# Two gated cross-attention layers, each followed by a mixture-of-experts feed-forward

A Trainium2 kernel in raw Bass, and a series of changes to it. Each change is traced through the code, then its result is given.

The 64 sequences are handled as 16 groups of `NB = 4`, and each group passes through the stages N, L0A, L0B, F0, L1 and F1. `run_stages` makes every engine walk a `FIRST` list, a 14-trip `LOOP` and a `LAST` list, which overlap the stages of neighbouring groups. TensorE writes matmul and transpose results into four `PA` banks, which ScalarE drains, and into three `PD` banks and `PM`, which VectorE drains, while GpSimd does elementwise work and the sync engine issues DMAs. Apart from the one-off use of `PM` that `bias1_full` announces, each bank use is a numbered job: `a_full`, `d_full` and `m_full` announce a filled bank, and `a_done`, `d_done` and `m_done` announce a drained one. `At` turns a stage-local job number into the running semaphore count from the `RAISED` totals.

## The inputs

The reference program's inputs, by name, type and shape:

~~~text
x: float32 [64, 128, 128]
ctx_1024: float32 [64, 120, 128]
mask_BxS2_if1: int32 [64, 120]
g_xattn: float32 [2]
g_ffn: float32 [2]
L0_xattn_ln_gamma: float32 [128]
L0_xattn_ln_beta: float32 [128]
L0_xattn_W_in: float32 [128, 1024]
L0_xattn_W_out: float32 [1024, 128]
L0_xattn_b_out: float32 [128]
L0_ffn_Wg_s: float32 [256, 128]
L0_ffn_Wu_s: float32 [256, 128]
L0_ffn_Wd_s: float32 [128, 256]
L0_ffn_Wg: float32 [8, 256, 128]
L0_ffn_Wu: float32 [8, 256, 128]
L0_ffn_Wd: float32 [8, 128, 256]
L0_ffn_Wr: float32 [8, 128]
L0_ffn_rb: float32 [8]
L1_xattn_Wq: float32 [128, 1024]
L1_xattn_bq: float32 [1024]
L1_xattn_Wk: float32 [128, 1024]
L1_xattn_bk: float32 [1024]
L1_xattn_Wv: float32 [128, 1024]
L1_xattn_bv: float32 [1024]
L1_xattn_Wo: float32 [1024, 128]
L1_xattn_bo: float32 [128]
L1_ffn_gate_w: float32 [8, 128]
L1_ffn_correction_bias: float32 [8]
L1_ffn_Wg: float32 [8, 128, 64]
L1_ffn_Wu: float32 [8, 128, 64]
L1_ffn_Wd: float32 [8, 64, 128]
L1_ffn_Wg_s: float32 [128, 64]
L1_ffn_Wu_s: float32 [128, 64]
L1_ffn_Wd_s: float32 [64, 128]
~~~

## The kernel

This version passes the check below. Parts that the changes do not touch are left out, as marked.

~~~python
from contextlib import ExitStack
import concourse.bass as bass
from concourse import mybir
F32 = mybir.dt.float32
I32 = mybir.dt.int32
ALU = mybir.AluOpType
ACT = mybir.ActivationFunctionType
AX_X = mybir.AxisListType.X
B, S, D = 64, 128, 128
SC = 120
H, DH = 16, 64
HD = H * DH
MT = HD // 128
NB = 4
G = B // NB
T = NB * S
TC = NB * SC
E = 8
I0 = 256
U0 = E + 1
U1 = E // 2 + 1
LN_EPS = 1e-5
COS_EPS = 1e-8
HALF_LOG_COS_EPS = -9.210340371976182
NORM2_MIN = 1e-19
MASKED = -1e30
ROUTE_SCALE = 2.5
HB = 4
BLK = NB * H // HB
A_BANKS, D_BANKS = 4, 3
RING = 4
A_JOBS = {"N": 0, "L0A": 2 + MT + 2 * NB, "L0B": 0, "L1": 2 + 2 * MT + BLK + 2 * NB, "F0": 1 + 2 * U0, "F1": 1 + U1}
D_JOBS = {"N": 0, "L0A": 2 * NB + 1, "L0B": BLK + 2 * NB, "L1": 2 * NB + BLK, "F0": 2 * U0 + U0, "F1": U1 + 2 * (U1 - 1) + 1}
M_JOBS = {"N": 0, "L0A": 1, "L0B": 1, "L1": 1, "F0": 1, "F1": 1}
LN1 = {"stat": NB, "aggr": NB, "rstd": 2}
RAISED = {
# ... lines 37 to 46 left out
FIRST = [("N", 0), ("L0A", 0), ("L0B", 0), ("N", 1), ("F0", 0), ("L0A", 1)]
LOOP = [("L0B", 1), ("L1", 0), ("N", 2), ("F0", 1), ("L0A", 2), ("F1", 0)]
LAST = [("L0B", 1), ("L1", 0), ("F0", 1), ("F1", 0), ("L1", 1), ("F1", 1)]
TRIPS = G - 2
def raised(stages, sem):
    return sum(RAISED[s].get(sem, 0) for s, _ in stages)
class At:
    def __init__(self, section, index, t):
        self.section, self.index, self.t = section, index, t
    def __call__(self, sem, k=0):
        if self.section is FIRST:
            return raised(FIRST[: self.index], sem) + k
        if self.section is LOOP:
            each = raised(LOOP, sem)
            n = raised(FIRST, sem) + raised(LOOP[: self.index], sem) + k
            return self.t * each + n if each else n
        return raised(FIRST, sem) + TRIPS * raised(LOOP, sem) + raised(LAST[: self.index], sem) + k
def run_stages(eng, programs):
    for n, (stage, d) in enumerate(FIRST):
        programs[stage](d, At(FIRST, n, 0))
    with eng.Fori(0, TRIPS) as t:
        for n, (stage, d) in enumerate(LOOP):
            programs[stage](t + d, At(LOOP, n, t))
    for n, (stage, d) in enumerate(LAST):
        programs[stage](TRIPS + d, At(LAST, n, 0))
def nothing(g, at):
    pass
def s_job(n):
    return n + sum(1 for k in range(2 * NB) if 2 * k + 3 < n)
def av_job(k):
    return min(2 * k + 4, BLK) + k
T_LAG, AV_LAG = 4, 6
def t_job(n):
    return 2 + 2 * MT + n + sum(1 for k in range(2 * NB) if 2 * k + 1 + AV_LAG - 1 < n + T_LAG)
def ot_job(k):
    return 2 + 2 * MT + min(2 * k + AV_LAG - T_LAG + 1, BLK) + k
def u0_job(u, half):
    return half if u == 0 else 2 + 3 * (u - 1) + half
def y0_job(u):
    return 3 * u + 4 if u < U0 - 1 else 3 * u + 2
def u1_job(u):
    return (0, 1)[u] if u < 2 else 3 * u - 3
def y1_job(u, part=0):
    if u == 0:
        return 2
    return (3 * u + 1 if u < U1 - 1 else 3 * u) + part
def flamingo_kernel(nc, x, ctx_in, mask, g_xattn, g_ffn, ln_gamma, ln_beta, w_in, w_out, b_out,
                    w0g, w0u, w0d, w0r, r0b, wq, bq, wk, bk, wv, bv, wo, bo,
                    w1r, c1b, w1g, w1u, w1d, w1gs, w1us, w1ds, out, scratch):
    with ExitStack() as ctx:
        def sb(name, shape, dt=F32):
            return ctx.enter_context(nc.sbuf_tensor(name, shape, dt))
        def sem(name):
            return ctx.enter_context(nc.semaphore(name))
# ... lines 101 to 129 left out
        before4 = sb("before4", [128, E // 2, E // 2])
        eps4 = sb("eps4", [128, NB])
        minus_half = sb("minus_half", [128, NB])
        x_in = sb("x_in", [128, NB, D])
        c_in = sb("c_in", [SC, NB, D])
        c_raw = sb("c_raw", [SC, NB, D])
        mask_in = sb("mask_in", [128, TC], I32)
        maskb = sb("maskb", [128, NB, SC])
        x1 = sb("x1", [128, NB, D])
        x2 = sb("x2", [128, NB, D])
        x3 = sb("x3", [128, NB, D])
        y_out = sb("y_out", [128, NB, D])
        stats = sb("stats", [128, 2 * NB, 6])
        mv = sb("mv", [128, 2 * NB, 2])
        rst = sb("rst", [128, 10, NB])
        held = sb("held", [128, 1])
        xn = {k: sb(f"xn_{k}", [128, NB, D]) for k in ("L0A", "F0", "L1", "F1")}
        xT = sb("xT", [128, T])
        xTf = sb("xTf", [128, T])
        cT = sb("cT", [128, NB, SC])
        qT = sb("qT", [128, MT, T])
        kz = sb("kz", [128, NB, MT, 2, SC])
        v_sb = sb("v_sb", [SC, NB, HD])
        qsq = sb("qsq", [128, 2, T])
        n2 = sb("n2", [128, 2, NB * H])
        lg2 = sb("lg2", [128, 2, NB * H])
        rn0 = sb("rn0", [128, 2, NB * H])
        nw = sb("nw", [128, 2, NB * H])
        nw2 = sb("nw2", [128, 2, NB * H])
        qrow = sb("qrow", [128, 2, NB * H])
        qrowT = sb("qrowT", [128, 128])
        zk = sb("zk", [SC, NB * H])
        rkh = sb("rkh", [SC, NB * H])
        er = sb("er", [128, RING, HB * S])
        pT_hid = sb("pT_hid", [128, RING * HB * S])
        pT = pT_hid[0:SC, :].rearrange("p (r h q) -> p r h q", r=RING, h=HB)
        hid = pT_hid[:].rearrange("p (u r t) -> p u r t", u=2, r=2)
        ab = sb("ab", [128, 2, NB, S])
        oT = sb("oT", [128, 2, NB, S])
        rmx = sb("rmx", [128, RING, HB])
        rsm = sb("rsm", [128, RING, HB])
        rrc = sb("rrc", [128, RING, HB])
        vsq = sb("vsq", [SC, HD])
        sg = oT[:].rearrange("p a b q -> p a (b q)")
        lgt = sb("lgt", [128, NB, E])
        gth = sb("gth", [128, NB, E])
        prob = sb("prob", [128, NB, E])
        biased = sb("biased", [128, NB, E])
        gsum = sb("gsum", [128, NB, E // 2])
        gsel = sb("gsel", [128, NB, E // 2])
        choice = sb("choice", [128, NB, E])
        cmp_a = sb("cmp_a", [128, NB, E, E])
        cmp_b = sb("cmp_b", [128, NB, E, E])
        rank = sb("rank", [128, NB, E])
        wsel = sb("wsel", [128, NB, E])
        wsum = sb("wsum", [128, NB])
        wrec = sb("wrec", [128, NB])
        cw0 = sb("cw0", [128, NB, E])
        cw1 = sb("cw1", [128, NB, E])
        PA = ctx.enter_context(nc.psum_tensor("PA", [128, A_BANKS, 512], F32))
        PD = ctx.enter_context(nc.psum_tensor("PD", [128, D_BANKS, 512], F32))
        PM = ctx.enter_context(nc.psum_tensor("PM", [128, 512], F32))
# ... lines 192 to 223 left out
        SMALL = [(gamma_sb[:], ln_gamma.rearrange("(p a) -> p a", a=1)), (beta_sb[:], ln_beta.rearrange("(p a) -> p a", a=1)),
# ... lines 225 to 231 left out
        N_SMALL = 16 * len(SMALL)
# ... lines 233 to 235 left out
        def _(sp):
            for dst, src in SMALL:
                sp.dma_start(dst, src).then_inc(w_small, 16)
            def s_n(g, at):
                if at.section is LOOP:
                    sp.wait_ge(res, at("res", -1))
                elif at.index:
                    sp.wait_ge(res, at("res"))
                sp.dma_start(x_in[:], x_g[g]).then_inc(x_loaded, 16)
                sp.dma_start(c_in[:], c_g[g]).then_inc(c_loaded, 16)
            def load_logs(g, n):
                sp.dma_start(er[0:SC, n % RING, :].rearrange("p (h q) -> p h q", h=HB),
                             scratch[g, n * HB:(n + 1) * HB, :].unsqueeze(0)
                             .broadcast_to([SC, HB, S])).then_inc(zq_loaded[n % RING], 16)
            def s_l0a(g, at):
                if at.section is FIRST and at.index == 1:
                    sp.dma_start(win_sb[:], w_in).then_inc(w_attn0, 16)
                    sp.dma_start(wout_sb[:], w_out).then_inc(w_attn0, 16)
                    sp.dma_start(w0g_sb[:], w0g).then_inc(w_ffn0, 16)
                    sp.dma_start(w0u_sb[:], w0u).then_inc(w_ffn0, 16)
# ... lines 256 to 271 left out
            def s_l0b(g, at):
                for k in range(2 * NB):
                    if k >= 2:
                        sp.wait_ge(d_done, at("d_done", av_job(k - 2) + 1))
                    rows = scratch[g, NB * H + k * 8:NB * H + k * 8 + 8, :].rearrange("(m r) q -> r m q", r=2)
                    for p in range(2):
                        sp.dma_start(ab[64 * p:64 * p + 64, k % 2, :, :],
                                     rows[p].unsqueeze(0).broadcast_to([64, NB, S])).then_inc(ab_loaded[k % 2], 16)
                    for n in (2 * k + RING, 2 * k + RING + 1):
                        if n < BLK:
                            sp.wait_ge(d_done, at("d_done", s_job(n - RING) + 1))
                            load_logs(g, n)
            def s_f0(g, at):
                if at.section is not FIRST:
                    sp.wait_ge(mask_ready, at("mask"))
                    sp.wait_ge(a_done, at("a_done"))
                sp.dma_start(c_raw[:], c_g[g]).then_inc(craw_loaded, 16)
                sp.dma_start(mask_in[:], mask_g[g].rearrange("(a n) -> a n", a=1).broadcast_to([128, TC])).then_inc(mask_loaded, 16)
            def s_f1(g, at):
                sp.wait_ge(d_done, at("d_done", D_JOBS["F1"]))
                sp.dma_start(out_g[g], y_out[:]).then_inc(out_written, 16)
# ... lines 293 to 295 left out
        N_CONST = 16
# ... lines 297 to 317 left out
            def rstd_of(at, k, n, src, dst, parts=128):
                pool.tensor_tensor(rst[0:parts, dst, :], src, eps4[0:parts, :], ALU.add).then_inc(rstd, 1)
                pool.wait_ge(rstd, at("rstd", k + 1))
                pool.tensor_tensor(rst[0:parts, dst, :], rst[0:parts, dst, :], minus_half[0:parts, :], ALU.pow).then_inc(rstd, 1)
# ... lines 322 to 334 left out
            def p_ln(at, slot):
                pool.wait_ge(aggr, at("aggr", NB))
                rstd_of(at, 0, 2, mv[:, 0:NB, 1], slot)
            def p_l0a(g, at):
                for m in range(MT):
                    pool.wait_ge(a_done, at("a_done", 2 + m + 1))
                    if m >= 2:
                        pool.wait_ge(a_full, at("a_full", 2 + m + 2))
                    pool.tensor_tensor(qsq[:, m % 2, :], qT[:, m, :], qT[:, m, :], ALU.mult).then_inc(qsq_ready, 1)
                pool.wait_ge(nrm, at("nrm", 7))
                pool.wait_ge(a_done, at("a_done", A_JOBS["L0A"]))
                for b in range(NB):
                    val = v_sb[:, b, :].rearrange("p (h d) -> p h d", h=H)
                    pool.tensor_tensor(val, val, rkh[:, b * H:(b + 1) * H].unsqueeze(2).broadcast_to([SC, H, DH]),
                                       ALU.mult).then_inc(vs_ready, 1)
            def p_l0b(g, at):
                pool.wait_ge(nrm, at("nrm"))
                for n in range(BLK):
                    pool.wait_ge(zq_loaded[n % RING], at("zq_in", 16 * (n // RING + 1)))
                    blk = er[0:SC, n % RING, :].rearrange("p (h q) -> p h q", h=HB)
                    pool.tensor_tensor(blk, blk, zk[:, n * HB:(n + 1) * HB].unsqueeze(2).broadcast_to([SC, HB, S]),
                                       ALU.add).then_inc(zadd, 1)
                p_ln(at, 5)
# ... lines 358 to 371 left out
            def p_f0(g, at):
                p_ln(at, 7)
            run_stages(pool, {"N": p_n, "L0A": p_l0a, "L0B": p_l0b, "L1": p_l1, "F0": p_f0, "F1": nothing})
        @block.scalar
        def _(act):
            act.wait_ge(w_small, N_SMALL)
            nc.scalar.activation(gates[:], gates_in[:], ACT.Tanh).then_inc(gated, 1)
            def bank(at, k):
                act.wait_ge(a_full, at("a_full", k + 1))
                return PA[:, k % A_BANKS, :]
            def a_l0a(g, at):
                nc.scalar.activation(xT[:], bank(at, 0), ACT.Identity, bias=beta_sb[:, 0:1],
                                     scale=gamma_sb[:, 0:1]).then_inc(a_done, 1)
                nc.scalar.activation(cT[:], bank(at, 1)[:, 0:TC].rearrange("p (b k) -> p b k", b=NB), ACT.Identity,
                                     bias=beta_sb[:, 0:1], scale=gamma_sb[:, 0:1]).then_inc(a_done, 1)
                def square(b):
                    act.wait_ge(d_done, at("d_done", 2 * b + 2))
                    if b >= 1:
                        act.wait_ge(kn2_ready, at("kn2", b))
                    nc.scalar.activation(vsq[:], v_sb[:, b, :], ACT.Square).then_inc(vsq_ready, 1)
                for m in range(MT):
                    nc.scalar.activation(qT[:, m, :], bank(at, 2 + m), ACT.Copy).then_inc(a_done, 1)
                    if m >= 3 and m % 2 == 1:
                        square((m - 3) // 2)
                square(NB - 1)
                for j in range(2 * NB):
                    b, t0 = j // 2, 4 * (j % 2)
                    src = bank(at, 2 + MT + j)[:, 0:4 * SC].rearrange("p (t k) -> p t k", t=4)
                    nc.scalar.activation(kz[0:64, b, t0:t0 + 4, 0, :], src[0:64], ACT.Copy)
                    nc.scalar.activation(kz[64:128, b, t0:t0 + 4, 1, :], src[64:128], ACT.Copy).then_inc(a_done, 1)
                act.wait_ge(nrm, at("nrm", 2))
                nc.scalar.activation(lg2[:], n2[:], ACT.Ln).then_inc(logs, 1)
                act.wait_ge(logs, at("logs", 1))
                nc.scalar.activation(rn0[:], lg2[:], ACT.Exp, scale=-0.5).then_inc(logs, 1)
            def a_l0b(g, at):
                for n in range(BLK):
                    act.wait_ge(zadd, at("zadd", n + 1))
                    nc.scalar.activation(er[0:SC, n % RING, :], er[0:SC, n % RING, :], ACT.Tanh).then_inc(tanh_ready, 1)
            def a_l1(g, at):
                act.wait_ge(w_small, N_SMALL)
                nc.scalar.activation(xT[:], bank(at, 0), ACT.Copy).then_inc(a_done, 1)
                nc.scalar.activation(cT[:], bank(at, 1)[:, 0:TC].rearrange("p (b k) -> p b k", b=NB),
                                     ACT.Copy).then_inc(a_done, 1)
                for m in range(MT):
                    nc.scalar.activation(qT[:, m, :], bank(at, 2 + 2 * m), ACT.Identity,
                                         bias=bq_sb[:, m:m + 1]).then_inc(a_done, 1)
                    src = bank(at, 3 + 2 * m)[:, 0:TC].rearrange("p (b k) -> p b k", b=NB)
                    nc.scalar.activation(kz[0:64, :, m, 0, :], src[0:64], ACT.Identity, bias=bk_sb[0:64, m:m + 1])
                    nc.scalar.activation(kz[64:128, :, m, 1, :], src[64:128], ACT.Identity,
                                         bias=bk_sb[64:128, m:m + 1]).then_inc(a_done, 1)
                for s in range(BLK + AV_LAG):
                    if 1 <= s <= BLK:
# ... lines 424 to 427 left out
                    if T_LAG <= s < BLK + T_LAG:
                        n = s - T_LAG
                        nc.scalar.activation(pT[:, n % RING, :, :], bank(at, t_job(n))[0:SC, :].rearrange(
                            "p (h q) -> p h q", h=HB), ACT.Copy).then_inc(a_done, 1)
                    if s >= AV_LAG and (s - AV_LAG) % 2 == 0:
                        k = (s - AV_LAG) // 2
                        nc.scalar.activation(oT[:, k % 2, :, :], bank(at, ot_job(k)).rearrange("p (m q) -> p m q", m=NB),
                                             ACT.Copy).then_inc(a_done, 1)
            def a_f0(g, at):
                nc.scalar.activation(xTf[:], bank(at, 0), ACT.Copy).then_inc(a_done, 1)
                act.wait_ge(m_done, at("m_done", 1))
                nc.scalar.activation(gth[:], lgt[:], ACT.Tanh, scale=0.5).then_inc(gate_ready, 1)
                for j in range(2 * U0):
                    if j >= 2:
                        act.wait_ge(d_done, at("d_done", u0_job((j - 2) // 2, j % 2) + 1))
                    nc.scalar.activation(sg[:, j % 2, :], bank(at, 1 + j), ACT.Silu).then_inc(a_done, 1)
            def a_f1(g, at):
                nc.scalar.activation(xTf[:], bank(at, 0), ACT.Copy).then_inc(a_done, 1)
                act.wait_ge(m_done, at("m_done", 1))
                nc.scalar.activation(gth[:], lgt[:], ACT.Tanh, scale=0.5).then_inc(gate_ready, 1)
                for j in range(U1):
                    if j >= 2:
                        act.wait_ge(d_done, at("d_done", u1_job(j - 2) + 1))
                    parts = 64 if j == 0 else 128
                    nc.scalar.activation(sg[0:parts, j % 2, :], bank(at, 1 + j)[0:parts, :], ACT.Silu).then_inc(a_done, 1)
            run_stages(act, {"N": nothing, "L0A": a_l0a, "L0B": a_l0b, "L1": a_l1, "F0": a_f0, "F1": a_f1})
        @block.vector
        def _(dve):
            dve.wait_ge(const, N_CONST)
            dve.wait_ge(gated, 1)
            dve.wait_ge(w_attn0, 32)
            nc.vector.tensor_scalar(wout_sb[:], wout_sb[:], gates[:, 0:1], 0.5, ALU.mult, ALU.mult).then_inc(scaled, 1)
            nc.vector.tensor_scalar(bias0_sb[:], bias0_sb[:], gates[:, 0:1], None, ALU.mult).then_inc(scaled, 1)
            nc.vector.tensor_scalar(bias1_sb[:], bias1_sb[:], gates[:, 1:2], None, ALU.mult).then_inc(scaled, 1)
            def scale_ffn0():
                dve.wait_ge(w_ffn0, 48)
                nc.vector.tensor_scalar(w0d_sb[:], w0d_sb[:], gates[:, 2:3], None, ALU.mult).then_inc(scaled, 1)
            def scale_rest():
                dve.wait_ge(w_attn1, 64)
                nc.vector.tensor_scalar(wo_sb[:], wo_sb[:], gates[:, 1:2], None, ALU.mult).then_inc(scaled, 1)
                for m in range(MT):
                    nc.vector.tensor_copy(oT[:].rearrange("p a b q -> p (a b) q")[:, m, :],
                                          bv_sb[:, m:m + 1].broadcast_to([128, 128])).then_inc(bvb, 1)
                dve.wait_ge(w_ffn1, 16 * 7)
                nc.vector.tensor_scalar(w1d_sb[:], w1d_sb[:], gates[:, 3:4], None, ALU.mult).then_inc(scaled, 1)
                dve.wait_ge(bias1_full, 1)
                nc.vector.tensor_tensor(bias1_sb[:], PM[:, 0:D], bias1_sb[:], ALU.add).then_inc(scaled, 1)
            def bank(at, k):
                dve.wait_ge(d_full, at("d_full", k + 1))
                return PD[:, k % D_BANKS, :]
            def row_stats(at, k, src, slot, parts):
                for b in range(NB):
                    nc.vector.bn_stats(stats[0:parts, slot + b, :], src[:, b, :]).then_inc(stat, 1)
                dve.wait_ge(stat, at("stat", k + NB))
                nc.vector.tensor_copy(held[0:parts, :], stats[0:parts, slot, 0:1])
                for b in range(NB):
                    nc.vector.bn_aggr(mv[0:parts, slot + b, :], stats[0:parts, slot + b, :]).then_inc(aggr, 1)
            def normalise(src, dst, slot, r, parts, ready):
                for b in range(NB):
                    nc.vector.tensor_scalar(dst[:, b, :], src[:, b, :], mv[0:parts, slot + b, 0:1],
                                            rst[0:parts, r, b:b + 1], ALU.subtract, ALU.mult).then_inc(ready, 1)
            def v_n(g, at):
                dve.wait_ge(x_loaded, at("x_in", 16))
                row_stats(at, 0, x_in, 0, 128)
                dve.wait_ge(c_loaded, at("c_in", 16))
                row_stats(at, NB, c_in, NB, SC)
                dve.wait_ge(rstd, at("rstd", 7))
                normalise(x_in, xn["L0A"], 0, 3, 128, xn0_ready)
                dve.wait_ge(rstd, at("rstd", 9))
                normalise(c_in, c_in, NB, 4, SC, xn0_ready)
            def v_l0a(g, at):
                def key_norms(b):
                    dve.wait_ge(vsq_ready, at("vsq", b + 1))
                    nc.vector.tensor_reduce(nw[0:SC, 1, b * H:(b + 1) * H],
                                            vsq[:].rearrange("p (h d) -> p h d", h=H), AX_X, ALU.add).then_inc(kn2_ready, 1)
                for j in range(2 * NB):
                    b, half = j // 2, j % 2
                    nc.vector.tensor_copy(v_sb[:, b, half * 512:half * 512 + 512], bank(at, j)[0:SC, :]).then_inc(d_done, 1)
                    if j >= 4 and j % 2 == 0:
                        key_norms((j - 4) // 2)
                key_norms(NB - 2)
                key_norms(NB - 1)
                dve.wait_ge(kn2_ready, at("kn2", NB))
                nc.vector.tensor_scalar(n2[0:SC, 1, :], nw[0:SC, 1, :], NORM2_MIN, None, ALU.max).then_inc(nrm, 1)
                dve.wait_ge(m_full, at("m_full", 1))
                nc.vector.tensor_scalar(n2[:, 0, :], PM[:, 0:NB * H], NORM2_MIN, None, ALU.max).then_inc(m_done, 1)
                dve.wait_ge(m_done, at("m_done", 1))
                nc.vector.tensor_scalar(nw[:], n2[:], -0.5, None, ALU.mult).then_inc(nrm, 1)
                dve.wait_ge(logs, at("logs", 2))
                dve.wait_ge(nrm, at("nrm", 2))
                nc.vector.tensor_tensor(nw2[:], rn0[:], rn0[:], ALU.mult).then_inc(nrm, 1)
                dve.wait_ge(nrm, at("nrm", 3))
                nc.vector.tensor_tensor(nw2[:], nw2[:], nw[:], ALU.mult).then_inc(nrm, 1)
                nc.vector.tensor_scalar(qrow[:, 0, :], lg2[:, 0, :], 0.25, None, ALU.mult).then_inc(nrm, 1)
                dve.wait_ge(nrm, at("nrm", 5))
                nc.vector.scalar_tensor_tensor(qrow[:, 1, :], nw2[:, 0, :], 1.5, rn0[:, 0, :], ALU.add, ALU.mult).then_inc(nrm, 1)
                nc.vector.scalar_tensor_tensor(rkh[:], nw2[0:SC, 1, :], 1.5, rn0[0:SC, 1, :], ALU.add, ALU.mult).then_inc(nrm, 1)
                nc.vector.tensor_scalar(zk[:], lg2[0:SC, 1, :], 0.25, -HALF_LOG_COS_EPS, ALU.mult, ALU.add).then_inc(nrm, 1)
                nc.vector.tensor_copy(qrowT[:], bank(at, 2 * NB)[:, 0:128]).then_inc(d_done, 1)
            def residual(at, src, bias, dst):
                dve.wait_ge(m_full, at("m_full", 1))
                nc.vector.tensor_tensor(dst[:], PM[:].rearrange("p (b d) -> p b d", b=NB), src[:], ALU.add).then_inc(m_done, 1)
                dve.wait_ge(m_done, at("m_done", 1))
                nc.vector.tensor_tensor(dst[:], dst[:], bias[:].unsqueeze(1).broadcast_to([128, NB, D]), ALU.add).then_inc(res, 1)
                dve.wait_ge(res, at("res", 1))
            def norm_of(at, src, dst, r, ready):
                row_stats(at, 0, src, 0, 128)
                dve.wait_ge(rstd, at("rstd", 2))
                normalise(src, dst, 0, r, 128, ready)
            def v_l0b(g, at):
                dve.wait_ge(scaled, 3)
                for s in range(BLK + 4):
                    if s < BLK:
                        dve.wait_ge(tanh_ready, at("tanh", s + 1))
                        nc.vector.scalar_tensor_tensor(pT[:, s % RING, :, :].rearrange("p h q -> p (h q)"),
                                                       er[0:SC, s % RING, :], 1.0, bank(at, s_job(s))[0:SC, :],
                                                       ALU.add, ALU.mult).then_inc(d_done, 1)
                    if s >= 3 and s % 2 == 1 and (s - 3) // 2 < 2 * NB:
                        k = (s - 3) // 2
# ... lines 547 to 595 left out
            def logits(at, bias, k):
                dve.wait_ge(m_full, at("m_full", 1))
                nc.vector.tensor_tensor(lgt[:], PM[:, 0:NB * E].rearrange("p (b e) -> p b e", b=NB), bias, ALU.add).then_inc(m_done, 1)
            def probabilities(at):
                dve.wait_ge(gate_ready, at("gate", 1))
                nc.vector.tensor_scalar(prob[:], gth[:], 0.5, 0.5, ALU.mult, ALU.add).then_inc(route, 1)
                dve.wait_ge(route, at("route", 1))
            def flat(tile):
                return tile[:].rearrange("p b e -> p (b e)")
            def router0(at):
                probabilities(at)
                ranks(at, 1, prob, before, E, cmp_a[:], cmp_b[:])
                nc.vector.scalar_tensor_tensor(flat(cw0), flat(rank), 2.0, flat(prob), ALU.is_lt, ALU.mult).then_inc(route, 1)
                dve.wait_ge(route, at("route", 7))
# ... lines 610 to 635 left out
            def v_f0(g, at):
# ... lines 637 to 639 left out
                for u in range(U0 + 1):
# ... lines 641 to 647 left out
                    if u >= 1:
# ... lines 649 to 651 left out
                        else:
# ... lines 653 to 657 left out
                            add.then_inc(d_done, 1)
                dve.wait_ge(d_done, at("d_done", D_JOBS["F0"]))
                norm_of(at, x2, xn["L1"], 7, xn2_ready)
            def v_f1(g, at):
                dve.wait_ge(m_full, at("m_full", 1))
                nc.vector.tensor_copy(lgt[:], PM[:, 0:NB * E].rearrange("p (b e) -> p b e", b=NB)).then_inc(m_done, 1)
                for u in range(U1 + 1):
                    if u < U1:
                        parts = 64 if u == 0 else 128
                        dve.wait_ge(a_done, at("a_done", 2 + u))
                        nc.vector.tensor_tensor(hid[0:parts, u % 2, 0, :], bank(at, u1_job(u))[0:parts, :],
                                                sg[0:parts, u % 2, :], ALU.mult).then_inc(d_done, 1)
                    if u == 1:
                        router1(at)
                        y = bank(at, y1_job(0)).rearrange("p (b d) -> p b d", b=NB)
                        store_taken(g, at)
                        nc.vector.tensor_tensor(y_out[:], y, x3[:], ALU.add).then_inc(d_done, 1)
                    if u >= 2:
                        for part in range(2):
                            dve.wait_ge(d_done, at("d_done", y1_job(u - 2, part if u > 2 else 0) + 1))
                            y = bank(at, y1_job(u - 1, part)).rearrange("p (b e d) -> p b e d", b=2, e=2)
                            for r in range(2):
                                e = 2 * (u - 2) + r
                                for b in range(2):
# ... lines 682 to 684 left out
                                    last = r == 1 and b == 1
                                    step.then_inc(d_done if last else added, 1)
                                if r == 0:
                                    dve.wait_ge(added, at("added", 3 * (2 * (u - 2) + part) + 2))
            def store_taken(g, at):
                dve.wait_ge(out_written, at("out"))
            def v_l0a_and_rest(g, at):
                v_l0a(g, at)
                if at.section is FIRST and at.index > 1:
                    scale_rest()
            run_stages(dve, {"N": v_n, "L0A": v_l0a_and_rest, "L0B": v_l0b, "L1": v_l1, "F0": v_f0, "F1": v_f1})
        @block.tensor
        def _(pe):
            def a_bank(at, k, needs=0):
                if k == 0:
                    if not (at.section is FIRST and at.index == 1):
                        pe.wait_ge(a_done, at("a_done"))
                elif max(k - A_BANKS + 1, needs) > 0:
                    pe.wait_ge(a_done, at("a_done", max(k - A_BANKS + 1, needs)))
                return PA[:, k % A_BANKS, :]
            def d_bank(at, k, needs=0):
                if k == 0:
                    if not (at.section is FIRST and at.index == 1):
                        pe.wait_ge(d_done, at("d_done"))
                elif max(k - D_BANKS + 1, needs) > 0:
                    pe.wait_ge(d_done, at("d_done", max(k - D_BANKS + 1, needs)))
                return PD[:, k % D_BANKS, :]
            def m_bank(at):
                if not (at.section is FIRST and at.index == 1):
                    pe.wait_ge(m_done, at("m_done"))
                return PM
            def turn_tiles(at, k, src, parts, width):
                dst = a_bank(at, k)
                for b in range(NB):
                    last = pe.transpose(dst[:, b * width:b * width + width], src[:, b, :], ident[0:parts, 0:parts])
                last.then_inc(a_full, 1)
            def head_norms(at, m):
                if m == 0:
                    m_bank(at)
                pe.wait_ge(qsq_ready, at("qsq", m + 1))
                for b in range(NB):
                    last = pe.matmul(PM[:, b * H + 2 * m:b * H + 2 * m + 2], qsq[:, m % 2, b * S:(b + 1) * S], halves[:],
                                     start=True, stop=True)
                if m == MT - 1:
                    last.then_inc(m_full, 1)
            def values(at, k, weights):
                b, half = k // 2, k % 2
                pe.matmul(d_bank(at, k)[0:SC, :], cT[:, b, :], weights[:, half * 512:half * 512 + 512],
                          start=True, stop=True).then_inc(d_full, 1)
            def t_l0a(g, at):
                if at.section is FIRST and at.index == 1:
                    pe.wait_ge(const, N_CONST)
                    pe.wait_ge(w_attn0, 32)
                pe.wait_ge(xn0_ready, at("xn0", -NB))
                turn_tiles(at, 0, xn["L0A"], 128, S)
                pe.wait_ge(xn0_ready, at("xn0"))
                turn_tiles(at, 1, c_in, SC, SC)
                for m in range(MT):
                    pe.matmul(a_bank(at, 2 + m, 1), win_sb[:, m * 128:(m + 1) * 128], xT[:], start=True, stop=True).then_inc(a_full, 1)
                    pe.wait_ge(a_done, at("a_done", 2))
                    values(at, m, win_sb)
                    if m >= 2:
                        head_norms(at, m - 2)
                for j in range(2 * NB):
                    b, t0 = j // 2, 4 * (j % 2)
                    pe.wait_ge(d_done, at("d_done", 2 * b + 2))
                    dst = a_bank(at, 2 + MT + j)
                    for i in range(4):
                        last = pe.transpose(dst[:, i * SC:(i + 1) * SC], v_sb[:, b, (t0 + i) * 128:(t0 + i + 1) * 128],
                                            ident[0:SC, 0:SC])
                    last.then_inc(a_full, 1)
                    if j < 2:
                        head_norms(at, MT - 2 + j)
                pe.wait_ge(nrm, at("nrm", 6))
                pe.transpose(d_bank(at, 2 * NB)[:, 0:128], qrow[:].rearrange("p a b -> p (a b)"), ident[:]).then_inc(d_full, 1)
                if at.section is FIRST and at.index > 1:
                    pe.wait_ge(scaled, 5)
                    pe.wait_ge(bvb, MT)
                    pe.wait_ge(m_done, at("m_done", 1))
# ... lines 764 to 766 left out
                    last.then_inc(bias1_full, 1)
                    pe.wait_ge(scaled, 7)
                    pe.wait_ge(w_small, N_SMALL)
            def attention_out(dst, k):
                b = k // 2
                for i in range(8):
                    h = 8 * (k % 2) + i
                    last = pe.matmul(dst[64 * (i % 2):64 * (i % 2) + 64, (i // 2) * S:(i // 2 + 1) * S],
                                     v_sb[:, b, h * DH:(h + 1) * DH], pT[:, (2 * k + i // 4) % RING, i % 4, :],
                                     start=True, stop=True)
                return last
            def project_out(k, weights):
                b, half = k // 2, k % 2
                for i in range(4):
                    last = pe.matmul(PM[:, b * D:(b + 1) * D], oT[:, k % 2, i, :], weights[:, 4 * half + i, :],
                                     start=(half == 0 and i == 0), stop=(half == 1 and i == 3))
                return last
            def t_l0b(g, at):
                pe.wait_ge(scaled, 3)
                for s in range(BLK + 6):
                    if s < BLK:
                        b = s * HB // H
                        if s == 0:
                            pe.wait_ge(a_done, at("a_done"))
                        dst = d_bank(at, s_job(s))
                        for i in range(HB):
# ... lines 793 to 795 left out
                        last.then_inc(d_full, 1)
                    if s >= 5 and s % 2 == 1 and (s - 5) // 2 < 2 * NB:
                        k = (s - 5) // 2
                        if k == 0:
                            m_bank(at)
                        pe.wait_ge(d_done, at("d_done", av_job(k) + 1))
                        last = project_out(k, wout_sb)
                        if k == 2 * NB - 1:
                            last.then_inc(m_full, 1)
                    if s >= 3 and s % 2 == 1 and (s - 3) // 2 < 2 * NB:
                        k = (s - 3) // 2
                        pe.wait_ge(vs_ready, at("vs", 0))
                        dst = d_bank(at, av_job(k), s_job(2 * k + 1) + 1)
                        attention_out(dst, k).then_inc(d_full, 1)
            def t_l1(g, at):
                pe.wait_ge(craw_loaded, at("craw_in"))
                pe.wait_ge(xn2_ready, at("xn2"))
                turn_tiles(at, 0, xn["L1"], 128, S)
                turn_tiles(at, 1, c_raw, SC, SC)
                for m in range(MT):
                    pe.matmul(a_bank(at, 2 + 2 * m, 2), wq_sb[:, m * 128:(m + 1) * 128], xT[:], start=True,
                              stop=True).then_inc(a_full, 1)
                    pe.matmul(a_bank(at, 3 + 2 * m)[:, 0:TC], wk_sb[:, m * 128:(m + 1) * 128],
                              cT[:].rearrange("p b k -> p (b k)"), start=True, stop=True).then_inc(a_full, 1)
                    values(at, m, wv_sb)
                for s in range(BLK + AV_LAG + 2):
                    if s < BLK:
                        b = s * HB // H
                        if s == 0:
                            pe.wait_ge(a_done, at("a_done", 2 + 2 * MT))
                        dst = d_bank(at, 2 * NB + s)
                        for i in range(2):
                            t = (s * HB + 2 * i) % H // 2
                            last = pe.matmul(dst[:, i * 2 * SC:(i + 1) * 2 * SC], qT[:, t, b * S:(b + 1) * S],
                                             kz[:, b, t, :, :].rearrange("p r k -> p (r k)"), start=True, stop=True)
                        last.then_inc(d_full, 1)
                    if T_LAG <= s < BLK + T_LAG:
                        n = s - T_LAG
                        dst = a_bank(at, t_job(n))
                        pe.wait_ge(pnorm, at("pnorm", n + 1))
                        for i in range(HB):
                            last = pe.transpose(dst[0:SC, i * S:(i + 1) * S], er[:, n % RING, i * SC:(i + 1) * SC], ident[:])
                        last.then_inc(a_full, 1)
                    if s >= AV_LAG + 2 and s % 2 == 0 and (s - AV_LAG - 2) // 2 < 2 * NB:
                        k = (s - AV_LAG - 2) // 2
                        if k == 0:
                            m_bank(at)
                        pe.wait_ge(a_done, at("a_done", ot_job(k) + 1))
                        last = project_out(k, wo_sb)
                        if k == 2 * NB - 1:
                            last.then_inc(m_full, 1)
                    if s >= AV_LAG and s % 2 == 0 and (s - AV_LAG) // 2 < 2 * NB:
                        k = (s - AV_LAG) // 2
                        dst = a_bank(at, ot_job(k), t_job(2 * k + 1) + 1)
                        attention_out(dst, k).then_inc(a_full, 1)
            def router(at, weights):
                m_bank(at)
                for b in range(NB):
                    last = pe.matmul(PM[:, b * E:(b + 1) * E], xTf[:, b * S:(b + 1) * S], weights[:], start=True, stop=True)
                last.then_inc(m_full, 1)
            def t_f0(g, at):
                if at.section is FIRST:
                    pe.wait_ge(scaled, 4)
                pe.wait_ge(xn1_ready, at("xn1"))
                turn_tiles(at, 0, xn["F0"], 128, S)
                pe.wait_ge(a_done, at("a_done", 1))
                router(at, w0r_sb)
                for u in range(U0 + 1):
                    if u < U0:
                        w = U0 - 1 if u == 0 else u - 1
                        for half in range(2):
                            cols = slice(half * 128, half * 128 + 128)
                            pe.matmul(a_bank(at, 1 + 2 * u + half), w0g_sb[:, w, cols], xTf[:], start=True, stop=True).then_inc(a_full, 1)
                            pe.matmul(d_bank(at, u0_job(u, half)), w0u_sb[:, w, cols], xTf[:], start=True, stop=True).then_inc(d_full, 1)
                    if u >= 1:
                        w = U0 - 1 if u == 1 else u - 2
                        dst = d_bank(at, y0_job(u - 1), u0_job(u - 1, 1) + 1)
                        for b in range(NB):
                            for half in range(2):
                                last = pe.matmul(dst[:, b * D:(b + 1) * D], hid[:, (u - 1) % 2, half, b * S:(b + 1) * S],
                                                 w0d_sb[:, w, half, :], start=(half == 0), stop=(half == 1))
                        last.then_inc(d_full, 1)
            def t_f1(g, at):
                pe.wait_ge(xn3_ready, at("xn3"))
                turn_tiles(at, 0, xn["F1"], 128, S)
                pe.wait_ge(a_done, at("a_done", 1))
                router(at, w1r_sb)
                for u in range(U1 + 1):
                    if u < U1:
                        w, rows = (U1 - 1, 64) if u == 0 else (u - 1, 128)
                        pe.matmul(a_bank(at, 1 + u)[0:rows, :], w1g_sb[:, w, 0:rows], xTf[:], start=True, stop=True).then_inc(a_full, 1)
                        pe.matmul(d_bank(at, u1_job(u))[0:rows, :], w1u_sb[:, w, 0:rows], xTf[:], start=True, stop=True).then_inc(d_full, 1)
                    if u == 1:
                        dst = d_bank(at, y1_job(0), u1_job(0) + 1)
                        for b in range(NB):
                            last = pe.matmul(dst[:, b * D:(b + 1) * D], hid[0:64, 0, 0, b * S:(b + 1) * S],
                                             w1d_sb[0:64, U1 - 1, 0, :], start=True, stop=True)
                        last.then_inc(d_full, 1)
                    if u >= 2:
                        for part in range(2):
                            dst = d_bank(at, y1_job(u - 1, part), u1_job(u - 1) + 1)
                            for i in range(2):
                                b = 2 * part + i
                                last = pe.matmul(dst[:, i * 256:(i + 1) * 256], hid[:, (u - 1) % 2, 0, b * S:(b + 1) * S],
                                                 w1d_sb[:, u - 2, :, :].rearrange("p r d -> p (r d)"), start=True, stop=True)
                            last.then_inc(d_full, 1)
            run_stages(pe, {"N": nothing, "L0A": t_l0a, "L0B": t_l0b, "L1": t_l1, "F0": t_f0, "F1": t_f1})
def kernel(**inputs):
    import numpy as _np
    import concourse.bacc as _bacc
    from concourse import mybir as _mybir
    from concourse.bass_utils import run_bass_kernel_spmd as _run
    w = {k: _np.asarray(v) for k, v in inputs.items()}
    def rows(a):
        return a.reshape(MT, 128, -1).transpose(1, 0, 2)
    def pairs(a):
        return a.transpose(1, 0, 2).reshape(D, E // 2, 128)
    def up0(routed, shared):
        return _np.concatenate([routed, shared[None]]).transpose(2, 0, 1)
# ... lines 915 to 932 left out
    args = {k: nc.dram_tensor(k, a.shape, _mybir.dt.from_np(a.dtype), kind="ExternalInput").ap() for k, a in arrays.items()}
    out = nc.dram_tensor("out", (B, S, D), F32, kind="ExternalOutput").ap()
    scratch = nc.dram_tensor("scratch", (G, 128, 128), F32, kind="Internal").ap()
# ... lines 936 to 939 left out
~~~

## The check

Each version is built for the chip and then run in the instruction-level simulator with its race detector on. The run must end, and the outputs must be finite and agree with the reference within bounds. A version can fail by a data race (a PSUM bank conflict among them), a semaphore race, a deadlock, NaN or inf, wrong values, a read of memory that it has not written, or a refusal by the build. The simulator fills memory that was never written with NaN and refuses most reads of bytes that still belong to an earlier tile.

## Change 1, to the kernel above

~~~diff
--- before.py
+++ after.py
@@ -456,7 +456,7 @@
             dve.wait_ge(const, N_CONST)
             dve.wait_ge(gated, 1)
             dve.wait_ge(w_attn0, 32)
-            nc.vector.tensor_scalar(wout_sb[:], wout_sb[:], gates[:, 0:1], 0.5, ALU.mult, ALU.mult).then_inc(scaled, 1)
+            nc.vector.tensor_scalar(wout_sb[:], wout_sb[:], gates[:, 0:1], None, ALU.mult).then_inc(scaled, 1)
             nc.vector.tensor_scalar(bias0_sb[:], bias0_sb[:], gates[:, 0:1], None, ALU.mult).then_inc(scaled, 1)
             nc.vector.tensor_scalar(bias1_sb[:], bias1_sb[:], gates[:, 1:2], None, ALU.mult).then_inc(scaled, 1)
             def scale_ffn0():
~~~

The change drops the constant 0.5 from the scaling of `wout_sb`, which is then multiplied by `gates[:, 0:1]` alone, with the `scaled` increment left in place. Two things are to be checked: whether the values in `pT`, formed in `v_l0b` from the tanh in `er` plus 1.0, carry the right total factor through `wout_sb`, and whether `scaled` still reaches 3 before `t_l0b` reads `wout_sb`.

`a_l0b` leaves a tanh in `er`, and `v_l0b` forms `pT` as (`er` + 1.0) times the score in its bank. The tanh argument z adds 0.25 times the query's log squared norm, from `qrow`, to `zk`, which holds 0.25 times the key's minus `HALF_LOG_COS_EPS`. Hence z is half of ln(|q||k| / 1e-8). The cosine weight |q||k| / (|q||k| + 1e-8) equals 0.5 * (1 + tanh z), which is close to 1 for ordinary norms, where 1 + tanh z is close to 2. So `pT` carries a factor of 2. `attention_out` and `project_out(k, wout_sb)` are linear, and in the version it starts from `wout_sb` supplied the matching 0.5. Now the total is 2, and `PM` holds twice the attention term.

The three opening `tensor_scalar` instructions still end in `.then_inc(scaled, 1)`, so `scaled` reaches 3, and `pe.wait_ge(scaled, 3)` heads `t_l0b`. The ordering holds. `residual` adds `PM` to a stream and a bias that were not doubled, so the sum itself is wrong.

Verdict: it gives wrong values.

Result: the version gave wrong values.

~~~text
output 0 (64, 128, 128): relative error 6.686e-01 (under 2e-2 is asked for); farthest at (54, 86, 124): -81.06317901611328 for -33.746517181396484
~~~

## Change 2, to the kernel above

~~~diff
--- before.py
+++ after.py
@@ -740,7 +740,8 @@
                 pe.wait_ge(xn0_ready, at("xn0"))
                 turn_tiles(at, 1, c_in, SC, SC)
                 for m in range(MT):
-                    pe.matmul(a_bank(at, 2 + m, 1), win_sb[:, m * 128:(m + 1) * 128], xT[:], start=True, stop=True).then_inc(a_full, 1)
+                    pe.wait_ge(a_done, at("a_done", 1))
+                    pe.matmul(a_bank(at, 2 + m), win_sb[:, m * 128:(m + 1) * 128], xT[:], start=True, stop=True).then_inc(a_full, 1)
                     pe.wait_ge(a_done, at("a_done", 2))
                     values(at, m, win_sb)
                     if m >= 2:
@@ -805,7 +806,8 @@
                     if s >= 3 and s % 2 == 1 and (s - 3) // 2 < 2 * NB:
                         k = (s - 3) // 2
                         pe.wait_ge(vs_ready, at("vs", 0))
-                        dst = d_bank(at, av_job(k), s_job(2 * k + 1) + 1)
+                        dst = d_bank(at, av_job(k))
+                        pe.wait_ge(d_done, at("d_done", s_job(2 * k + 1) + 1))
                         attention_out(dst, k).then_inc(d_full, 1)
             def t_l1(g, at):
                 pe.wait_ge(craw_loaded, at("craw_in"))
~~~

In `t_l0a` and `t_l0b` the change takes the `needs` argument out of a bank call and writes it as a separate `pe.wait_ge`, before `a_bank` in one and after `d_bank` in the other. Two things are to be checked: whether `xT` is written before the `win_sb` matmuls read it, and whether `attention_out` starts only once its `PD` bank is drained and both its `pT` blocks are written.

In `a_l0a` the instruction that writes `xT` raises `a_done` first and the one that writes `cT` second. The Trainium skill's page on PSUM states that ScalarE and VectorE queues are strict FIFO and that an increment attached to an instruction fires on its completion, so `at("a_done", 1)` means `xT` is written. `a_bank(at, 2 + m)` keeps its drain bound m - 1: no wait for m = 0 and 1, then 1 to 6. The two waits together ask for max(m - 1, 1), which is what the single call asked for.

`av_job(k)` runs 4, 7, 10, 13, 16, 19, 22, 23. `d_bank` waits for that number minus 2, so the job three earlier, the former holder of the bank, is drained. The new wait asks for 2, 4, 7, 10, 13, 16, 19, 22: job `s_job(2 * k + 1)`, the write of the later `pT` block, is done, and block 2k has an earlier job. Both waits precede `attention_out`, `d_done` only rises, and neither exceeds the old maximum, so no circle arises.

Verdict: it passes the check.

Result: the version passed the check.

## Change 3, to the kernel above

~~~diff
--- before.py
+++ after.py
@@ -813,7 +813,8 @@
                 turn_tiles(at, 0, xn["L1"], 128, S)
                 turn_tiles(at, 1, c_raw, SC, SC)
                 for m in range(MT):
-                    pe.matmul(a_bank(at, 2 + 2 * m, 2), wq_sb[:, m * 128:(m + 1) * 128], xT[:], start=True,
+                    pe.wait_ge(a_done, at("a_done", 2))
+                    pe.matmul(a_bank(at, 2 + 2 * m), wq_sb[:, m * 128:(m + 1) * 128], xT[:], start=True,
                               stop=True).then_inc(a_full, 1)
                     pe.matmul(a_bank(at, 3 + 2 * m)[:, 0:TC], wk_sb[:, m * 128:(m + 1) * 128],
                               cT[:].rearrange("p b k -> p (b k)"), start=True, stop=True).then_inc(a_full, 1)
@@ -846,7 +847,8 @@
                             last.then_inc(m_full, 1)
                     if s >= AV_LAG and s % 2 == 0 and (s - AV_LAG) // 2 < 2 * NB:
                         k = (s - AV_LAG) // 2
-                        dst = a_bank(at, ot_job(k), t_job(2 * k + 1) + 1)
+                        dst = a_bank(at, ot_job(k))
+                        pe.wait_ge(a_done, at("a_done", t_job(2 * k + 1) + 1))
                         attention_out(dst, k).then_inc(a_full, 1)
             def router(at, weights):
                 m_bank(at)
~~~

In `t_l1` the change replaces the `needs` argument of two `a_bank` calls with explicit `pe.wait_ge` calls on `a_done`, one before the bank is taken and one after. Two things are to be checked: whether `attention_out` writes its `PA` bank only after that bank is drained and `pT` holds both blocks, and whether `xT` and `cT` are complete before the `wq_sb` and `wk_sb` matmuls.

`ot_job(k)` runs 21, 24, 27, 30, 33, 36, 39, 41. `a_bank(at, ot_job(k))` waits for that number minus 3, so the job four earlier, the former holder of the `PA` bank, is drained. The new wait asks for `t_job(2 * k + 1) + 1`: 20, 23, 26, 29, 32, 35, 38, 41. Job `t_job(n)` is ScalarE's copy into `pT[:, n % RING, :, :]`. The Trainium skill's page on PSUM gives ScalarE a strict FIFO queue and ties an attached increment to completion, so blocks 2k and 2k + 1 are both written. Both waits precede `attention_out`. The second is the larger each time and equals the former bound, so no later count is demanded.

In `a_l1` the first two `a_done` increments come from the writes of `xT` and `cT`, so the wait for 2 covers both ahead of the `wq_sb` and `wk_sb` matmuls. `a_bank(at, 2 + 2 * m)` still asks for 2m - 1, from 1 at m = 1 to 13 at m = 7. At m = 0 banks 2 and 3 are free, since job 0 in `turn_tiles` waited for every earlier job.

Verdict: it passes the check.

Result: the version passed the check.

## Change 4, to the kernel above

~~~diff
--- before.py
+++ after.py
@@ -869,7 +869,8 @@
                             pe.matmul(d_bank(at, u0_job(u, half)), w0u_sb[:, w, cols], xTf[:], start=True, stop=True).then_inc(d_full, 1)
                     if u >= 1:
                         w = U0 - 1 if u == 1 else u - 2
-                        dst = d_bank(at, y0_job(u - 1), u0_job(u - 1, 1) + 1)
+                        dst = d_bank(at, y0_job(u - 1))
+                        pe.wait_ge(d_done, at("d_done", u0_job(u - 1, 1) + 1))
                         for b in range(NB):
                             for half in range(2):
                                 last = pe.matmul(dst[:, b * D:(b + 1) * D], hid[:, (u - 1) % 2, half, b * S:(b + 1) * S],
@@ -886,14 +887,17 @@
                         pe.matmul(a_bank(at, 1 + u)[0:rows, :], w1g_sb[:, w, 0:rows], xTf[:], start=True, stop=True).then_inc(a_full, 1)
                         pe.matmul(d_bank(at, u1_job(u))[0:rows, :], w1u_sb[:, w, 0:rows], xTf[:], start=True, stop=True).then_inc(d_full, 1)
                     if u == 1:
-                        dst = d_bank(at, y1_job(0), u1_job(0) + 1)
+                        dst = d_bank(at, y1_job(0))
+                        pe.wait_ge(d_done, at("d_done", u1_job(0) + 1))
                         for b in range(NB):
                             last = pe.matmul(dst[:, b * D:(b + 1) * D], hid[0:64, 0, 0, b * S:(b + 1) * S],
                                              w1d_sb[0:64, U1 - 1, 0, :], start=True, stop=True)
                         last.then_inc(d_full, 1)
                     if u >= 2:
                         for part in range(2):
-                            dst = d_bank(at, y1_job(u - 1, part), u1_job(u - 1) + 1)
+                            dst = d_bank(at, y1_job(u - 1, part))
+                            if part == 0:
+                                pe.wait_ge(d_done, at("d_done", u1_job(u - 1) + 1))
                             for i in range(2):
                                 b = 2 * part + i
                                 last = pe.matmul(dst[:, i * 256:(i + 1) * 256], hid[:, (u - 1) % 2, 0, b * S:(b + 1) * S],
~~~

In `t_f0` and `t_f1` the change moves the `needs` bound of the down-projection `d_bank` calls into separate waits on `d_done`, issued for `part == 0` only in the routed loop of `t_f1`. Two things are to be checked: whether `hid` is written before the `part == 1` matmuls read it, and whether every `PD` bank taken through `y0_job` or `y1_job` has been drained before it is overwritten.

In `v_f1` the write of unit u's `hid` raises `d_done` as job `u1_job(u)`: 0, 1, 3, 6, 9. For u = 2 to 5 the `part == 0` wait asks for 2, 4, 7, 10, so unit u - 1 is written, and the `part == 1` matmuls follow that wait in the same PE stream. Their own `d_bank` asks for still more: jobs 5, 8, 11, 13 need 3, 6, 9, 11. The Trainium skill's page on PSUM makes VectorE strict FIFO, with attached increments fired on completion, so these counts follow job order.

`d_bank` waits for the job number minus 2, which drains the bank's holder three jobs earlier. In `t_f1`, jobs 4, 7, 10, 12 need 2, 5, 8, 10. Job 2 needs no wait of its own, since `d_bank(at, 0)` waited for all earlier stages. In `t_f0`, `y0_job` gives 4, 7, up to 25, then 26, needing 2, 5, up to 23, then 24. The separate wait asks for 2, 4, 7, up to 22, then 25. Both precede the matmuls, so together they hold the old maximum.

Verdict: it passes the check.

Result: the version passed the check.
